# Vision transformer block with windowed attention and top-2 mixture of experts

A Trainium2 kernel in raw Bass, and a series of changes to it. Each change is traced through the code, then its result is given.

The kernel runs one transformer block over 64 images of 197 tokens, then a top-2 mixture of eight experts over batches of 384 sorted rows. In `attention_part` each engine runs its own program through `pipeline`: at trip t every stage works on image t minus that stage's delay, with eight trips unrolled at each end and a `Fori` loop between them. Sync loads patches, copies keys from `qk16` into the single block-diagonal buffer `k_diag`, and brings values through `v_dram` into two alternating `v_diag` buffers. PE forms scores and weighted values in PSUM, while vector, scalar and Pool split, normalise, copy and scatter. Order between the engines comes from hand-placed semaphores that count images, steps, matmul groups or DMA increments; `zero_mem` is raised by three of Pool's memsets, two of them at the start.

## The inputs

The reference program's inputs, by name, type and shape:

~~~text
x: float32 [64, 3, 224, 224]
L0_tok_W: float32 [192, 768]
L0_tok_b: float32 [192]
L0_tok_class_token: float32 [1, 192]
L0_tok_pos_embed: float32 [197, 192]
L0_attn_w_qkv: float32 [192, 576]
L0_attn_w_proj: float32 [192, 192]
L0_attn_b_proj: float32 [192]
L0_ffn_router_w: float32 [8, 192]
L0_ffn_w1: float32 [8, 192, 768]
L0_ffn_b1: float32 [8, 768]
L0_ffn_w2: float32 [8, 768, 192]
L0_ffn_b2: float32 [8, 192]
~~~

## The kernel

This version passes the check below. Parts that the changes do not touch are left out, as marked.

~~~python
from contextlib import ExitStack
import numpy as np
import concourse.bass as bass
from concourse import mybir
F32 = mybir.dt.float32
F16 = mybir.dt.float16
BF16 = mybir.dt.bfloat16
U16 = mybir.dt.uint16
U32 = mybir.dt.uint32
I32 = mybir.dt.int32
ALU = mybir.AluOpType
ACT = mybir.ActivationFunctionType
AX = mybir.AxisListType
IMGS, CHANS, SIDE, NPATCH = 64, 3, 224, 14
PATCH = SIDE // NPATCH
SEQ = NPATCH * NPATCH + 1
D = 192
DIN = CHANS * PATCH * PATCH
KIN = DIN // 128
HEADS, DH = 12, 16
REACH = 6
WINDOWS, QUERIES, KEYS = 7, 30, 42
SLOTS = 8
TRIO, QUADS = 3, 4
VKEYS, VCOLS = TRIO * KEYS, HEADS * (DH + 1)
ROWS = 100
SPAN = 2 * ROWS
TILE_ROWS = (ROWS, SEQ - ROWS)
QUERY_WIDTH = QUERIES * (WINDOWS - 1) + 32
KEY_WIDTH = QUERIES * (WINDOWS - 1) + KEYS
assert WINDOWS * QUERIES >= SEQ and QUERIES + 2 * REACH <= KEYS and TRIO * QUADS == HEADS
EXPERTS, FF = 8, 768
MF = FF // 128
WS = 64.0
EPS = 1e-5
MASKED = -1e30
CHOSEN = 2
TOKENS = IMGS * SEQ
NUMBER_AT = 2 * D
WEIGHT_AT = NUMBER_AT + 2
PAYLOAD = WEIGHT_AT + 2 * EXPERTS
BATCH = 384
PARTS = BATCH // 128
REGION = TOKENS + BATCH
SPARE = EXPERTS * REGION
BATCHES = (CHOSEN * TOKENS + EXPERTS * (BATCH - 1)) // BATCH
HEAD = (BATCHES - 2) % 4
HEAD += 4 * (HEAD < 3)
THIRD_UP, THIRD_SHIFT = 171, 9
assert PARTS == 3 and all(n * THIRD_UP >> THIRD_SHIFT == n // 3 for n in range((TOKENS + BATCH) // 128 + 1))
STEPS, COUNTS_READ = 25, 13
PART_AT = (0, 5, 11, COUNTS_READ, STEPS)
STACK = [list(range(128)), list(range(128, 192)) + list(range(64)), list(range(64, 192))]
PRODUCTS = [(0, 0, 0), (1, 1, 0), (2, 2, 0), (0, 0, 1), (1, 1, 1)]
def need(eng, sem, value):
    if not isinstance(value, int) or value > 0:
        eng.wait_ge(sem, value)
def need_apart(eng, sem, value, met):
    eng.wait_ge(*met)
    eng.wait_ge(sem, value)
def pipeline(eng, body):
    for t in range(8):
        body(t, t % 4, t // 4)
    with eng.Fori(2, IMGS // 4) as p:
        for k in range(4):
            body(4 * p + k, k, p)
    for t in range(IMGS, IMGS + 8):
        body(t, t % 4, t // 4)
def runs(t, behind):
    return not isinstance(t, int) or behind <= t < IMGS + behind
def images(n):
    return min(n, IMGS) if isinstance(n, int) else n
def groups(t, k, p, behind):
    return 2 * p + (k - behind) // 2, (k - behind) % 2 == 0 and runs(t, behind)
EARLY = 7
def expert_loaded(t):
    if isinstance(t, int):
        if 1 <= t <= EARLY:
            return t - 1
        if IMGS <= t < IMGS + EXPERTS - EARLY:
            return t - IMGS + EARLY
    return None
def vit_tower(nc, xt, w_embed, bias_tab, pos, w_qk, w_v, w_p, b_p, router, w1, b1, w2, b2,
              ident, band, above, numbers, token_no, fill, region_at, out):
    sorted_dram = nc.dram_tensor("sorted_scratch", (SPARE + BATCH, PAYLOAD), U16).ap()
    with ExitStack() as ctx:
        def sb(name, shape, dt):
            return ctx.enter_context(nc.sbuf_tensor(name, shape, dt))
# ... lines 89 to 91 left out
        b1s = sb("b1s", [128, EXPERTS, MF], F32)
        ones16 = sb("ones16", [128, 128], F16)
        batch_row = sb("batch_row", [1, BATCHES], I32)
        batch_expert = sb("batch_expert", [1, BATCHES], I32)
        attention_part(nc, xt, w_embed, bias_tab, pos, w_qk, w_v, w_p, b_p, router, w1, w2, b1, ident, band,
                       above, token_no, region_at, numbers, fill, ident16, w1s, w2s, b1s, ones16,
                       batch_row, batch_expert, sorted_dram, out)
        experts_part(nc, sorted_dram, batch_row, batch_expert, ident16, w1s, w2s, b1s, b2, out)
def attention_part(nc, xt, w_embed, bias_tab, pos, w_qk, w_v, w_p, b_p, router, w1, w2, b1, ident, band,
                   above, token_no, region_at, numbers, fill, ident16, w1s, w2s, b1s, ones16,
                   batch_row, batch_expert, sorted_dram, out):
    v_handle = nc.dram_tensor("v_scratch", (4, KEY_WIDTH, VCOLS), F32)
    v_dram = v_handle.ap()
    with ExitStack() as ctx:
        def sb(name, shape, dt):
            return ctx.enter_context(nc.sbuf_tensor(name, shape, dt))
        def pb(name, shape, dt):
            return ctx.enter_context(nc.psum_tensor(name, shape, dt))
        def sem(name):
            return ctx.enter_context(nc.semaphore(name))
# ... lines 112 to 115 left out
        tokens = sb("tokens", [ROWS, IMGS, 2], mybir.dt.int16)
        bandb = sb("bandb", [128, 2, KEYS], BF16)
        we = sb("we", [128, KIN, D], F32)
        tab = sb("tab", [ROWS, 2, D], F32)
# ... lines 120 to 125 left out
        wqk, wv, wp, wr = weights16.values()
        bp = sb("bp", [128, D], F16)
        carrier = sb("carrier", [32, 2], F32)
        half_pow = sb("half_pow", [128, 2], F32)
        eps = sb("eps", [128, 2], F32)
        MAP = [1, BATCHES, EXPERTS]
# ... lines 132 to 143 left out
        qk16 = [sb(f"qk16_{k}", [128, 2, 3, QUERY_WIDTH], F16) for k in range(2)]
        k_diag = sb("k_diag", [128, 2, HEADS, KEY_WIDTH], F16)
        v_rows = sb("v_rows", [ROWS, 2, HEADS, DH + 1], F32)
        v_diag = [sb(f"v_diag{k}", [VKEYS, WINDOWS, VCOLS], F32) for k in range(2)]
        prob = sb("prob", [128, 2, HEADS, KEYS], F32)
        flat = prob[:].rearrange("p n h c -> p (n h c)")
        late = stage1[:].rearrange("p a c -> p (a c)")
        above32, bandf = flat[:, 0:128], flat[:, 128:128 + 2 * KEYS].rearrange("p (n c) -> p n c", n=2)
        bp32 = flat[0:64, 256:256 + D]
        table_sizes = [BATCHES * EXPERTS] * 2 + [BATCHES] * 4 + [EXPERTS] * 4 + [EXPERTS + 1, EXPERTS]
        tables = [late[0:1, sum(table_sizes[:n]):sum(table_sizes[:n + 1])] for n in range(len(table_sizes))]
# ... lines 155 to 161 left out
        os_ = sb("os", [128, 2, 2 * D], F16)
        oT = sb("oT", [128, 3, SLOTS * QUERIES], F16)
        h2 = sb("h2", [ROWS, 2, D], F32)
        st2 = sb("st2", [ROWS, 2, 6], F32)
# ... lines 166 to 185 left out
        counts = mixed[0:ROWS, 2 * VCOLS:2 * VCOLS + 5 * EXPERTS].rearrange("p (n e) -> p n e", e=EXPERTS)
        names = ("first_in tab_set load_c zero_mem pad_set weights embedded h1_set stats1 aggr1 rstd1 normed1 hi1 lo1 turned1 xT_set qk_done "
                 "qk_hi_set qk_lo_set k_diag_set v_done v_set v_out norm_done o_hi_set "
                 "max_set scored shifted exp_set prob_turned p_set "
                 "o_lo_set o_turned oT_set proj_done h2_set stats2 aggr2 rstd2 normed2 hi2 lo2 den_set "
                 "pv_done var1 var2 setup1 setup2 turned2 xT2_set routed logit_set step weighed marks_set counted carried staged split_hi split_lo h2_out "
                 "later_in filled end_set table_step").split()
        s = {n: sem(n) for n in names}
        s_patch = [sem(f"patches_in{k}") for k in range(2)]
        s_vin = [sem(f"v_in{k}") for k in range(2)]
        s_sent = [sem(f"sent{k}") for k in range(4)]
        SENT = 16 * 2 * CHOSEN
        KDMA, VDMA = 16 * HEADS, 16 * TRIO
        def slot(n, c):
            return 4 * n + c < WINDOWS
        block = ctx.enter_context(nc.Block())
        @block.sync
        def _(sp):
            for dst, src in ((we[:], w_embed), (tab[:], bias_tab), (post[:], pos)):
                sp.dma_start(dst, src).then_inc(s["first_in"], 16)
            sp.dma_start(patches[0][:], xt[0:1].rearrange("a p k n -> p (a k) n")).then_inc(s_patch[0], 16)
            for dst, src in ((identf[:], ident), (bandf, band),
                             (weights32["wqk"], w_qk), (weights32["wv"], w_v),
                             (weights32["wp"], w_p), (weights32["wr"], router), (above32, above), (tokens[:], token_no)):
                sp.dma_start(dst, src).then_inc(s["load_c"], 16)
            sp.dma_start(region_end[0][:], region_at).then_inc(s["load_c"], 16)
            sp.wait_ge(s["zero_mem"], 1)
            for n, row in enumerate((0, 32)):
                sp.dma_start(bp32[row:row + 1, :], b_p).then_inc(s["setup1"], 16)
            sp.wait_ge(s["zero_mem"], 2)
            after = REACH + SPAN
            sp.dma_start(v_dram[:, 0:REACH, :].rearrange("a r c -> r a c"), v_diag[0][0:REACH, 0:4, :]).then_inc(s["pad_set"], 16)
            sp.dma_start(v_dram[:, after:KEY_WIDTH, :].rearrange("a r c -> r a c"), v_diag[0][0:KEY_WIDTH - after, 0:4, :]).then_inc(s["pad_set"], 16)
            def body(t, k, p):
                g, a = t - 1, t - 2
                if runs(t, 0) and not (isinstance(t, int) and t == 0):
                    need(sp, s["embedded"], t - 1)
                    src = xt[t:t + 1] if isinstance(t, int) else xt[bass.ds(t, 1)]
                    sp.dma_start(patches[k % 2][:], src.rearrange("a p k n -> p (a k) n")).then_inc(s_patch[k % 2], 16)
                if runs(t, 2):
                    if runs(t, 3):
                        sp.wait_ge(s["max_set"], 2 * a)
                    else:
                        sp.wait_ge(s["qk_lo_set"], a + 1)
                    for h in range(HEADS):
                        chunk, at = (1, DH * h) if h < 8 else (2, 64 + DH * (h - 8))
                        to = DH * (h % 8)
                        sp.dma_start(k_diag[to:to + DH, :, h, REACH:REACH + SPAN],
                                     qk16[k % 2][at:at + DH, :, chunk, 0:SPAN]).then_inc(s["k_diag_set"], 16)
                    sp.wait_ge(s["v_out"], 16 * (a + 1))
                    if isinstance(t, int) and t == 2:
                        sp.wait_ge(s["pad_set"], 32)
                    for r in range(TRIO):
                        src = bass.AP(v_handle, ((k - 2) % 4 * KEY_WIDTH) * VCOLS + r * QUADS * (DH + 1),
                                      [[VCOLS, KEYS], [QUERIES * VCOLS, WINDOWS], [1, QUADS * (DH + 1)]])
                        cols = slice(r * QUADS * (DH + 1), (r + 1) * QUADS * (DH + 1))
                        sp.dma_start(v_diag[k % 2][r * KEYS:(r + 1) * KEYS, :, cols], src).then_inc(s_vin[k % 2], 16)
                if runs(t, 1):
                    sp.wait_ge(s["v_set"], g + 1)
                    sp.dma_start(v_dram[(k - 1) % 4, REACH:REACH + SPAN, :].rearrange("(n p) c -> p n c", n=2),
                                 v_rows[:].rearrange("p n h d -> p n (h d)")).then_inc(s["v_out"], 16)
                if isinstance(t, int) and t == EARLY - 1:
                    sp.dma_start(b1s[:], b1).then_inc(s["later_in"], 16)
                if isinstance(t, int) and t == IMGS + 2:
                    sp.wait_ge(s["embedded"], IMGS)
                    sp.dma_start(fill_rows, fill).then_inc(s["later_in"], 16)
                if isinstance(t, int) and t == IMGS + 3:
                    sp.wait_ge(s["split_lo"], EXPERTS)
                    sp.dma_start(number, numbers).then_inc(s["later_in"], 16)
                    sp.dma_start(base, region_at[0:1, :]).then_inc(s["later_in"], 16)
            pipeline(sp, body)
            sp.wait_ge(s["zero_mem"], 3)
            sp.dma_start(out[TOKENS:TOKENS + BATCH, :].rearrange("(p r) c -> p (r c)", r=PARTS), zero_rows).then_inc(s["filled"], 16)
            sp.wait_ge(s["later_in"], 64)
            sp.dma_start(sorted_dram[SPARE:SPARE + BATCH, :].rearrange("(p r) c -> p r c", r=PARTS), fill_rows).then_inc(s["filled"], 16)
            sp.wait_ge(s["end_set"], 1)
            for e in range(EXPERTS):
                at = sp.value_load(end_i[0:1, e:e + 1], min_val=e * REGION, max_val=e * REGION + TOKENS)
                sp.dma_start(sorted_dram[bass.ds(at, BATCH), :].rearrange("(p r) c -> p r c", r=PARTS), fill_rows)\
                  .then_inc(s["filled"], 16)
            sp.wait_ge(s["filled"], 16 * (EXPERTS + 2))
        @block.gpsimd
        def _(pool):
            pool.memset(half_pow[:], -0.5)
            pool.memset(eps[:], EPS)
            pool.memset(bp32[:], 0.0)
            pool.memset(bp[:], 0.0).then_inc(s["zero_mem"], 1)
            pool.wait_ge(s["zero_mem"], 1)
            pool.memset(ones16[:], 1.0)
            pool.memset(carrier[:], 0.0).then_inc(s["carried"], 1)
            for e in range(EXPERTS):
                pool.memset(rank[:, e:e + 1], float(EXPERTS - e))
            for a in qk16:
                pool.memset(a[:], 0.0)
            for a in v_diag:
                pool.memset(a[:], 0.0)
            pool.memset(v_rows[:], WS)
            pool.memset(k_diag[:], 0.0).then_inc(s["zero_mem"], 1)
            def rsqrt(mv, rs, number, n_th):
                pool.wait_ge(s["aggr" + number], n_th)
                pool.tensor_tensor(mv[:, :, 1], mv[:, :, 1], eps[0:ROWS, :], ALU.add).then_inc(s["var" + number], 1)
                pool.wait_ge(s["var" + number], n_th)
                need(pool, s["normed" + number], n_th - 1)
                pool.tensor_tensor(rs[:], mv[:, :, 1], half_pow[0:ROWS, :], ALU.pow).then_inc(s["rstd" + number], 1)
            def body(t, k, p):
                f, c, d = t, t - 3, t - 4
                if runs(t, 4):
                    rsqrt(mv2, rs2, "2", d + 1)
                    pool.wait_ge(s["hi2"], d + 1)
                    dst = payload[:, 2 * k:2 * k + 2, :].bitcast(F16)
                    pool.tensor_tensor(dst[:, :, D:2 * D], xn2[:], dst[:, :, 0:D], ALU.subtract).then_inc(s["lo2"], 1)
                if isinstance(t, int) and t == IMGS + 2:
                    pool.wait_ge(s["embedded"], IMGS)
                    pool.memset(zero_rows, 0.0).then_inc(s["zero_mem"], 1)
                if runs(t, 0):
                    rsqrt(mv1, rs1, "1", f + 1)
                    pool.wait_ge(s["hi1"], f + 1)
                    need(pool, s["turned1"], f)
                    pool.tensor_tensor(xs1[:, :, D:], xn1[:], xs1[:, :, 0:D], ALU.subtract).then_inc(s["lo1"], 1)
                if runs(t, 3):
                    pool.wait_ge(s["o_hi_set"], c + 1)
                    need(pool, s["o_turned"], c)
                    pool.tensor_tensor(os_[:, :, D:], on[:], os_[:, :, 0:D], ALU.subtract).then_inc(s["o_lo_set"], 1)
                if runs(t, 7):
                    grp, gk = 2 * p + (k - 7) // 2, (k - 7) // 2 % 2
                    pool.wait_ge(s["step"], STEPS * (grp + 1))
                    pool.wait_ge(s["carried"], t - 6)
                    pool.tensor_tensor(carrier[:, 1:2], carrier[:, 0:1], carrier[:, 0:1], ALU.mult).then_inc(s["carried"], 1)
                    for n in range(2):
                        rows = TILE_ROWS[n]
                        for j in range(CHOSEN):
                            at = place[gk][0:rows, 2 * ((k - 7) % 2) + n, j:j + 1]
                            pool.indirect_dma_start(out=sorted_dram, out_offset=bass.IndirectOffsetOnAxis(ap=at, axis=0),
                                                    in_=payload[0:rows, 2 * ((k + 1) % 4) + n, :], in_offset=None).then_inc(s_sent[(k + 1) % 4], 16)
            pipeline(pool, body)
            for k in range(4):
                pool.wait_ge(s_sent[k], SENT * IMGS // 4)
        @block.scalar
        def _(act):
# ... lines 325 to 332 left out
            for row in (0, 32):
                act.mul(bp[row:row + 1, :], bp32[row:row + 1, :], WS).then_inc(s["weights"], 1)
            def pieces(bank):
                return bank[:].bitcast(F16)[:, 0:6 * ROWS].rearrange("p (n c r) -> p n c r", n=2, c=3)
            def body(t, k, p):
# ... lines 338 to 349 left out
                if runs(t, 4):
                    act.wait_ge(s["o_turned"], d + 1)
                    need(act, s["proj_done"], d)
                    act.copy(oT[:].rearrange("p c (x q) -> p c x q", q=QUERIES),
                             far[:].bitcast(F16)[:, 0:6 * 128].rearrange("p (c x r) -> p c x r", c=3, r=32)[:, :, :, 0:QUERIES]).then_inc(s["oT_set"], 1)
                if runs(t, 5):
                    act.wait_ge(s["turned2"], b + 1)
# ... lines 357 to 361 left out
                if runs(t, 5):
                    act.wait_ge(s["routed"], b + 1)
                    if k % 2:
                        need(act, s["marks_set"], groups(t, k, p, 5)[0])
                    at = 2 * ((k - 5) % 2)
                    act.mul(logit[:, at:at + 2, :], far[0:ROWS, 0:2 * EXPERTS].rearrange("p (n e) -> p n e", n=2), 1.0 / WS)\
                       .then_inc(s["logit_set"], 1)
                if runs(t, 1):
                    act.wait_ge(s["qk_done"], g + 1)
                    need(act, s["scored"], 2 * (g - 1))
                    act.copy(qk16[(k - 1) % 2][:, 0, :, 0:SPAN], qk[:, 0:3, 0:SPAN]).then_inc(s["qk_hi_set"], 1)
                    act.wait_ge(s["v_done"], g + 1)
                    need(act, s["v_out"], 16 * g)
                    if isinstance(t, int) and t == 1:
                        act.wait_ge(s["zero_mem"], 2)
                    act.copy(v_rows[:, :, :, 0:DH], token_bank[0:ROWS, 0:2 * D].rearrange("p (n x e) -> p n x e", n=2, e=DH)).then_inc(s["v_set"], 1)
                if runs(t, 3):
                    need(act, s["pv_done"], c)
                    for n in range(2):
                        act.wait_ge(s["prob_turned"], 2 * c + n + 1)
                        act.copy(pT[:, n].rearrange("p m q -> p (m q)"), scores[0:VKEYS, n, :]).then_inc(s["p_set"], 1)
                if runs(t, 4):
                    act.wait_ge(s["h2_set"], d + 1)
                    for n in range(2):
                        at, rows = d * SEQ + ROWS * n, TILE_ROWS[n]
                        to = out[at:at + rows, :] if isinstance(at, int) else out[bass.ds(at, rows), :]
                        act.dma_start(to, h2[0:rows, n, :]).then_inc(s["h2_out"], 16)
                    act.wait_ge(s["normed2"], d + 1)
# ... lines 390 to 410 left out
        def _(dve):
# ... lines 412 to 414 left out
            def statistics(h, st, mv, number, n_th):
                need(dve, s["rstd" + number], n_th - 1)
                for n in range(2):
                    ins = dve.bn_stats(st[:, n, :], h[:, n, :])
                ins.then_inc(s["stats" + number], 1)
                need_apart(dve, s["stats" + number], n_th, (s["first_in"], 48))
                for n in range(2):
                    ins = dve.bn_aggr(mv[:, n, :], st[:, n, :])
                ins.then_inc(s["aggr" + number], 1)
            def normalise(h, mv, rs, xn, number, n_th):
                dve.wait_ge(s["rstd" + number], n_th)
                need(dve, s["lo" + number], n_th - 1)
                for n in range(2):
                    ins = dve.tensor_scalar(xn[:, n, :], h[:, n, :], mv[:, n, 0:1], rs[:, n:n + 1], ALU.subtract, ALU.mult)
                ins.then_inc(s["normed" + number], 1)
            def over_experts(x):
                return x[:].unsqueeze(2).to_broadcast(T8)
            def route_steps(grp, gk, part):
                count = [PART_AT[part]]
                def then(ins):
                    count[0] += 1
                    ins.then_inc(s["step"], 1)
                    dve.wait_ge(s["step"], STEPS * grp + count[0])
                def choose(j):
                    then(dve.tensor_reduce(best[:], tmp[:], AX.X, ALU.max))
                    then(dve.tensor_tensor(chosen[j][:], tmp[:], over_experts(best), ALU.is_equal))
# ... lines 441 to 477 left out
            def body(t, k, p):
# ... lines 479 to 483 left out
                if runs(t, 1):
                    dve.wait_ge(s["qk_hi_set"], g + 1)
                    dve.tensor_tensor(qk16[(k - 1) % 2][:, 1, :, 0:SPAN], qk[:, 0:3, 0:SPAN], qk16[(k - 1) % 2][:, 0, :, 0:SPAN],
                                      ALU.subtract).then_inc(s["qk_lo_set"], 1)
                if runs(t, 4):
                    dve.wait_ge(s["proj_done"], d + 1)
# ... lines 490 to 519 left out
                if runs(t, 3):
                    dve.wait_ge(s["pv_done"], c + 1)
                    o = mixed[:, 0:2 * VCOLS].rearrange("p (n h e) -> p n h e", n=2, h=HEADS)
                    dve.reciprocal(rden[:], o[:, :, :, DH]).then_inc(s["den_set"], 1)
# ... lines 524 to 534 left out
                if runs(t, 2):
                    for n in range(2):
                        dve.wait_ge(s["scored"], 2 * a + n + 1)
                        dve.tensor_reduce(mx[:, n], scores[:, n, 0:HEADS * KEYS].rearrange("p (h c) -> p h c", c=KEYS), AX.X, ALU.max)\
                           .then_inc(s["max_set"], 1)
                    need(dve, s["prob_turned"], 2 * a)
                    for n in range(2):
                        dve.wait_ge(s["max_set"], 2 * a + n + 1)
                        dve.tensor_tensor(prob[:, n], scores[:, n, 0:HEADS * KEYS].rearrange("p (h c) -> p h c", c=KEYS),
                                          mx[:, n].unsqueeze(2).to_broadcast([128, HEADS, KEYS]), ALU.subtract).then_inc(s["shifted"], 1)
            pipeline(dve, body)
            last_end = region_end[IMGS // CHOSEN % 2]
# ... lines 547 to 549 left out
            def then(ins):
                steps[0] += 1
                ins.then_inc(s["table_step"], 1)
                dve.wait_ge(s["table_step"], steps[0])
# ... lines 554 to 567 left out
            then(dve.tensor_reduce(sums[0], passed, AX.X, ALU.add))
            then(dve.tensor_scalar(batch_expert[:], sums[0], float(EXPERTS - 1), None, ALU.min))
            then(dve.tensor_tensor(begun, begun, passed, ALU.subtract))
            then(dve.tensor_reduce(sums[1], begun, AX.X, ALU.add))
# ... lines 572 to 577 left out
        def _(pe):
            def turn(src, dst, place):
                rows = src.shape[0]
                for n in range(2):
                    for c in range(3):
                        at = place(n, c)
                        ins = pe.transpose(dst[:, at:at + rows], src[:, n, 128 * c:128 * c + 128], ident16[0:rows, 0:rows])
                return ins
            def body(t, k, p):
                f, g, a, c, d, b = (t - n for n in range(6))
                if isinstance(t, int) and t == 0:
                    pe.wait_ge(s["first_in"], 48)
                if isinstance(t, int) and t == 1:
                    pe.wait_ge(s["zero_mem"], 2)
                    pe.wait_ge(s["setup2"], 2)
                    pe.matmul(mixed[:, 0:2 * VCOLS].rearrange("p (n r) -> p n r", n=4), ones16[:],
                              ones16[:, 0:VCOLS // 2].unsqueeze(1).to_broadcast([128, 4, VCOLS // 2]), start=True, stop=True)
                def embed(n, part):
                    for x in part:
                        ins = pe.matmul(near[0:ROWS, n * D:n * D + D], patches[k % 2][:, x, n * ROWS:n * ROWS + ROWS],
                                        we[:, x, :], start=(x == 0), stop=(x == KIN - 1))
                    return ins
# ... lines 600 to 604 left out
                if counted:
                    pe.wait_ge(s["marks_set"], grp + 1)
                    pe.wait_ge(s["norm_done"], images(c))
                    for n in range(5):
                        for i in range(min(n + 1, 4)):
                            rows = TILE_ROWS[i % 2]
                            ins = pe.matmul(counts[:, n, :], (above16 if i == n else ones16)[0:rows, 0:ROWS], marks[0:rows, i, :],
                                            start=(i == 0), stop=(i == min(n, 3)))
                    ins.then_inc(s["counted"], 1)
                if runs(t, 1):
# ... lines 615 to 623 left out
                if runs(t, 5):
                    pe.wait_ge(s["lo2"], b + 1)
                    if runs(t, 1):
                        pe.wait_ge(s["xT_set"], g + 1)
                    else:
                        pe.wait_ge(s["v_set"], IMGS)
                        pe.wait_ge(s["xT2_set"], b)
# ... lines 631 to 633 left out
                if runs(t, 1):
                    pe.wait_ge(s["xT_set"], g + 1)
                    need(pe, s["qk_lo_set"], g)
                    for j in range(3):
                        for i, (x, w, half) in enumerate(PRODUCTS):
# ... lines 639 to 641 left out
                if runs(t, 5):
                    pe.wait_ge(s["xT2_set"], b + 1)
                    if runs(t, 4):
                        pe.wait_ge(s["oT_set"], d + 1)
                    else:
                        pe.wait_ge(s["h2_set"], IMGS)
                    for n in range(2):
# ... lines 649 to 665 left out
                if runs(t, 4):
                    pe.wait_ge(s["oT_set"], d + 1)
                    if runs(t, 5):
                        pe.wait_ge(s["logit_set"], b + 1)
                    for n in range(2):
                        dst = far[0:ROWS, n * D:n * D + D]
                        pe.matmul(dst, ones16[:, 0:ROWS], bp[:], start=True, stop=False)
                        for j, (x, w, half) in enumerate(PRODUCTS):
                            ins = pe.matmul(dst, oT[:, x, n * ROWS:n * ROWS + ROWS], wp[half][:, w, :], start=False, stop=(j == len(PRODUCTS) - 1))
                    ins.then_inc(s["proj_done"], 1)
                if runs(t, 0):
                    embed(1, range(KIN)).then_inc(s["embedded"], 1)
                if runs(t, 3):
                    pe.wait_ge(s["p_set"], 2 * (c + 1))
                    pe.wait_ge(s_vin[(k - 3) % 2], VDMA * ((k - 3) // 2 + 1 + 2 * p))
                    need(pe, s["norm_done"], c)
                    if counted:
                        pe.wait_ge(s["step"], STEPS * grp + COUNTS_READ)
                    for n in range(2):
                        for m in range(QUADS):
                            for w in range(4):
                                if slot(n, w):
                                    at = n * VCOLS + m * TRIO * (DH + 1)
                                    values = v_diag[(k - 3) % 2][:, 4 * n + w, :].rearrange("p (r m e) -> p r m e", r=TRIO, m=QUADS)[:, :, m, :]
                                    ins = pe.matmul(mixed[32 * w:32 * w + 32, at:at + TRIO * (DH + 1)].rearrange("p (r e) -> p r e", r=TRIO),
                                                    pT[:, n, m, 32 * w:32 * w + 32], values, start=True, stop=True)
                    ins.then_inc(s["pv_done"], 1)
                if runs(t, 2):
                    pe.wait_ge(s["k_diag_set"], KDMA * (a + 1))
                    for n in range(2):
                        pe.matmul(scores[:, n, 0:HEADS * KEYS].rearrange("p (h c) -> p h c", c=KEYS), identb[:],
                                  bandb[:, n, :].unsqueeze(1).to_broadcast([128, HEADS, KEYS]), start=True, stop=False)
                    for n in range(2):
                        for j, (of_q, of_k) in enumerate(((0, 0), (1, 0), (0, 1))):
                            for chunk, heads in ((0, slice(0, 8)), (2, slice(8, HEADS))):
                                for w in range(4):
                                    closes = j == 2 and chunk == 2
                                    if slot(n, w) or closes:
                                        at = QUERIES * min(4 * n + w, WINDOWS - 1)
                                        dst = scores[32 * w:32 * w + 32, n, heads.start * KEYS:heads.stop * KEYS]
                                        ins = pe.matmul(dst.rearrange("p (h c) -> p h c", c=KEYS), qk16[k % 2][:, of_q, chunk, at:at + 32],
                                                        k_diag[:, of_k, heads, at:at + KEYS], start=False, stop=closes)
                        ins.then_inc(s["scored"], 1)
            pipeline(pe, body)
def batch_pipeline(eng, body):
    for u in range(HEAD):
        body(u, u % 4, u // 4)
    with eng.Fori(0, (BATCHES - 2 - HEAD) // 4) as p:
        for k in range(HEAD, HEAD + 4):
            body(4 * p + k, k % 4, p + k // 4)
    for u in range(BATCHES - 2, BATCHES):
        body(u, u % 4, u // 4)
def experts_part(nc, sorted_dram, batch_row, batch_expert, ident16, w1s, w2s, b1s, b2, out):
    with ExitStack() as ctx:
        def sb(name, shape, dt):
            return ctx.enter_context(nc.sbuf_tensor(name, shape, dt))
        def pb(name, shape, dt):
            return ctx.enter_context(nc.psum_tensor(name, shape, dt))
        def sem(name):
            return ctx.enter_context(nc.semaphore(name))
        rows = [sb(f"rows{k}", [128, PARTS, PAYLOAD], U16) for k in range(4)]
        token = [sb(f"token{k}", [128, PARTS], U32) for k in range(4)]
        weight = [sb(f"weight{k}", [128, PARTS], F32) for k in range(4)]
        b2s = sb("b2s", [128, EXPERTS, D], F32)
        bias2 = [sb(f"bias2_{k}", [128, D], F32) for k in range(4)]
        bias = [sb(f"bias{k}", [128, MF], F32) for k in range(2)]
        xT = [sb(f"e_xT{k}", [128, PARTS, 3, 128], F16) for k in range(2)]
        act_out = sb("act_out", [128, MF, BATCH], F32)
        g_hi = [sb(f"g_hi{k}", [128, MF, BATCH], F16) for k in range(2)]
        g_lo = [sb(f"g_lo{k}", [128, MF, BATCH], F16) for k in range(2)]
        y = [sb(f"y{k}", [128, PARTS, D], F32) for k in range(2)]
        carrier = sb("e_carrier", [32, 2], F32)
        up = [pb(f"up{k}", [128, BATCH], F32) for k in range(3)]
        down = pb("down", [128, PARTS, 512], F32)
        turned = pb("turned", [128, 2, 512], F32)
        s = {n: sem("e_" + n) for n in "turned xT_set up_done gelu_done hi_done lo_done down_done y_set biased meta_set memory carried b2_in".split()}
        s_rows = [sem(f"e_rows{k}") for k in range(4)]
        s_sent = [sem(f"e_sent{k}") for k in range(2)]
        SENT = 16 * PARTS
        block = ctx.enter_context(nc.Block())
        def last(u, back=0):
            return isinstance(u, int) and u >= BATCHES - 1 - back
        def rows_in(eng, k, p):
            eng.wait_ge(s_rows[k], 16 * (p + 1))
        def expert_of(eng, u):
            at = batch_expert[0:1, u:u + 1] if isinstance(u, int) else batch_expert[0:1, bass.ds(u, 1)]
            return eng.value_load(at, min_val=0, max_val=EXPERTS - 1)
        @block.sync
        def _(sp):
            def load(u, k):
                at = batch_row[0:1, u:u + 1] if isinstance(u, int) else batch_row[0:1, bass.ds(u, 1)]
                row = sp.value_load(at, min_val=0, max_val=SPARE)
                sp.dma_start(rows[k][:], sorted_dram[bass.ds(row, BATCH), :].rearrange("(p r) c -> p r c", r=PARTS))\
                  .then_inc(s_rows[k], 16)
            load(0, 0)
            load(1, 1)
            sp.dma_start(b2s[:], b2.to_broadcast([128, EXPERTS, D])).then_inc(s["b2_in"], 16)
            def body(u, k, p):
                if not last(u, 1):
                    need(sp, s["turned"], u - 1)
                    need(sp, s["meta_set"], u - 1)
                    load(u + 2, (k + 2) % 4)
            batch_pipeline(sp, body)
        @block.gpsimd
        def _(pool):
            pool.memset(carrier[:], 0.0).then_inc(s["memory"], 1)
            pool.wait_ge(s["memory"], 1)
            def body(u, k, p):
                pool.wait_ge(s["y_set"], u + 1)
                need(pool, s_sent[1 - k % 2], SENT * (2 * p + (k + 1) // 2))
                need(pool, s["carried"], u)
                pool.tensor_tensor(carrier[:, 1:2], carrier[:, 0:1], carrier[:, 0:1], ALU.mult).then_inc(s["carried"], 1)
                for n in range(PARTS):
                    pool.indirect_dma_start(out=out, out_offset=bass.IndirectOffsetOnAxis(ap=token[k][:, n:n + 1], axis=0),
                                            in_=y[k % 2][:, n, :], in_offset=None, compute_op=ALU.add).then_inc(s_sent[k % 2], 16)
            batch_pipeline(pool, body)
            for k in range(2):
                pool.wait_ge(s_sent[k], SENT * ((BATCHES + 1 - k) // 2))
        @block.scalar
        def _(act):
            def take(u, k):
                act.wait_ge(s["turned"], u + 1)
                need(act, s["up_done"], MF * (u - 1))
                act.copy(xT[k % 2][:].rearrange("p n c r -> p (n c r)"), turned[:].rearrange("p b n -> p (b n)").bitcast(F16)[:, 0:3 * BATCH])\
                   .then_inc(s["xT_set"], 1)
            def gelu(u, k):
                act.wait_ge(s["meta_set"], u + 1)
                for m in range(MF):
                    act.wait_ge(s["up_done"], MF * u + m + 1)
                    need(act, s["lo_done"], MF // 2 * (u - 1) + m // 2 + 1)
                    act.activation(act_out[:, m, :], up[m % 3][:], ACT.Gelu, bias=bias[k % 2][:, m:m + 1], scale=1.0 / WS)\
                       .then_inc(s["gelu_done"], 1)
            take(0, 0)
            take(1, 1)
            gelu(0, 0)
            def body(u, k, p):
                if not last(u, 1):
                    take(u + 2, k + 2)
                if not last(u):
                    gelu(u + 1, k + 1)
            batch_pipeline(act, body)
        @block.vector
        def _(dve):
            def meta(u, k, p):
                e = expert_of(dve, u)
                rows_in(dve, k, p)
                need(dve, s["gelu_done"], MF * (u - 1))
                dve.tensor_scalar(bias[k % 2][:], b1s[:, bass.ds(e, 1), :].rearrange("p a m -> p (a m)"), 0.0, None, ALU.add)
                dve.tensor_scalar(bias2[k][:], b2s[:, bass.ds(e, 1), :].rearrange("p a d -> p (a d)"), WS, None, ALU.mult)
                dve.tensor_scalar(weight[k][:], rows[k][:, :, WEIGHT_AT:PAYLOAD].bitcast(F32)[:, :, bass.ds(e, 1)].rearrange("p n a -> p (n a)"),
                                  0.0, None, ALU.add)
                dve.tensor_copy(token[k][:], rows[k][:, :, NUMBER_AT:WEIGHT_AT].bitcast(U32).rearrange("p n a -> p (n a)"))\
                   .then_inc(s["meta_set"], 1)
            def split(u, k):
                for j in range(MF // 2):
                    m = slice(2 * j, 2 * j + 2)
                    dve.wait_ge(s["gelu_done"], MF * u + 2 * j + 2)
                    need(dve, s["down_done"], u - 1)
                    dve.tensor_copy(g_hi[k % 2][:, m, :], act_out[:, m, :]).then_inc(s["hi_done"], 1)
                    dve.wait_ge(s["hi_done"], MF // 2 * u + j + 1)
                    dve.tensor_tensor(g_lo[k % 2][:, m, :], act_out[:, m, :], g_hi[k % 2][:, m, :], ALU.subtract).then_inc(s["lo_done"], 1)
            dve.wait_ge(s["b2_in"], 16)
            meta(0, 0, 0)
            meta(1, 1, 0)
            split(0, 0)
            def body(u, k, p):
                if not last(u):
                    split(u + 1, k + 1)
                need(dve, s_sent[k % 2], SENT * (2 * p + k // 2))
                if not last(u, 1):
                    meta(u + 2, (k + 2) % 4, p + (k + 2) // 4)
                dve.wait_ge(s["down_done"], u + 1)
                wide = [128, PARTS, D]
                dst = y[k % 2][:]
                dve.tensor_tensor(dst, down[:, :, 0:D], bias2[k][:].unsqueeze(1).to_broadcast(wide), ALU.add).then_inc(s["biased"], 1)
                dve.wait_ge(s["biased"], u + 1)
                dve.tensor_tensor(dst, dst, weight[k][:].unsqueeze(2).to_broadcast(wide), ALU.mult).then_inc(s["y_set"], 1)
            batch_pipeline(dve, body)
        @block.tensor
        def _(pe):
            def turn(u, k, p):
                rows_in(pe, k, p)
                need(pe, s["xT_set"], u)
                for n in range(PARTS):
                    for c in range(3):
                        bank, at = (3 * n + c) // 8, (3 * n + c) % 8 * 128
                        ins = pe.transpose(turned[:, bank, :].bitcast(F16)[:, at:at + 128], rows[k][:, n, 128 * c:128 * c + 128].bitcast(F16), ident16[:])
                ins.then_inc(s["turned"], 1)
            def up_product(u, k, e):
                pe.wait_ge(s["xT_set"], u + 1)
                for m in range(MF):
                    need(pe, s["gelu_done"], MF * u + m - 2)
                    for j, (c, w, h) in enumerate(PRODUCTS):
                        ins = pe.matmul(up[m % 3][:], w1s[h][:, bass.ds(e, 1), w, 128 * m:128 * m + 128].rearrange("p a c -> p (a c)"),
                                        xT[k % 2][:, :, c, :], start=(j == 0), stop=(j == len(PRODUCTS) - 1))
                    ins.then_inc(s["up_done"], 1)
            def down_product(u, k, e):
                pe.wait_ge(s["lo_done"], MF // 2 * (u + 1))
                need(pe, s["biased"], u)
                for n in range(PARTS):
                    dst = down[:, n, 0:D]
                    cols = slice(128 * n, 128 * n + 128)
                    for m in range(MF):
                        high, low = (w2s[h][:, bass.ds(e, 1), m, :] for h in range(2))
                        pe.matmul(dst, g_hi[k % 2][:, m, cols], high, start=(m == 0), stop=False)
                        pe.matmul(dst, g_hi[k % 2][:, m, cols], low, start=False, stop=False)
                        ins = pe.matmul(dst, g_lo[k % 2][:, m, cols], high, start=False, stop=(m == MF - 1))
                ins.then_inc(s["down_done"], 1)
            turn(0, 0, 0)
            turn(1, 1, 0)
            up_product(0, 0, expert_of(pe, 0))
            def body(u, k, p):
                if not last(u, 1):
                    turn(u + 2, (k + 2) % 4, p + (k + 2) // 4)
                if not last(u):
                    up_product(u + 1, k + 1, expert_of(pe, u + 1))
                down_product(u, k, expert_of(pe, u))
            batch_pipeline(pe, body)
# ... lines 884 to 890 left out
    def two_tiles(a):
        a = np.concatenate([a, np.zeros((SPAN - SEQ, D), f)])
        return np.ascontiguousarray(a.reshape(2, ROWS, D).transpose(1, 0, 2))
    def stacked(w):
        return np.ascontiguousarray(np.asarray(w)[np.array(STACK)].transpose(1, 0, 2))
# ... lines 896 to 931 left out
def kernel(**inputs):
# ... lines 933 to 936 left out
    for name, a in lay_out(**inputs).items():
        a = np.ascontiguousarray(a)
        arrays[f"in_{name}"] = a
        args[name] = nc.dram_tensor(f"in_{name}", a.shape, mybir.dt.from_np(a.dtype), kind="ExternalInput").ap()
    args["out"] = nc.dram_tensor("out_0", (TOKENS + BATCH, D), F32, kind="ExternalOutput").ap()
# ... lines 942 to 945 left out
~~~

## The check

Each version is built for the chip and then run in the instruction-level simulator with its race detector on. The run must end, and the outputs must be finite and agree with the reference within bounds. A version can fail by a data race (a PSUM bank conflict among them), a semaphore race, a deadlock, NaN or inf, wrong values, a read of memory that it has not written, or a refusal by the build. The simulator fills memory that was never written with NaN and refuses most reads of bytes that still belong to an earlier tile.

## Change 1, to the kernel above

~~~diff
--- before.py
+++ after.py
@@ -223,10 +223,9 @@
                     src = xt[t:t + 1] if isinstance(t, int) else xt[bass.ds(t, 1)]
                     sp.dma_start(patches[k % 2][:], src.rearrange("a p k n -> p (a k) n")).then_inc(s_patch[k % 2], 16)
                 if runs(t, 2):
-                    if runs(t, 3):
-                        sp.wait_ge(s["max_set"], 2 * a)
-                    else:
-                        sp.wait_ge(s["qk_lo_set"], a + 1)
+                    split, read = a + 1, 2 * a
+                    sp.wait_ge(s["qk_lo_set"], split)
+                    need(sp, s["scored"], read)
                     for h in range(HEADS):
                         chunk, at = (1, DH * h) if h < 8 else (2, 64 + DH * (h - 8))
                         to = DH * (h % 8)
~~~

Before the copies into k_diag, sync now always waits for qk_lo_set and, from the second image on, for scored, instead of for max_set with qk_lo_set as the fallback. Two things are to be checked: whether every copy into k_diag follows both the split of its qk16 source and the last matmul reading k_diag, and whether each refill of v_diag follows the pv matmuls reading that buffer.

Sync writes image a's keys into the single `k_diag` at trip t = a + 2, reading both halves of `qk16[k % 2]`. Vector writes the low half behind its wait for `qk_hi_set` and raises `qk_lo_set` once per image, so a + 1 covers both halves of image a. The readers of `k_diag` are the score matmuls, which raise `scored` twice per image; 2 * a means that images 0 to a - 1 are scored. At a = 0 `need` emits nothing, no score matmul precedes, and sync's wait for `zero_mem` at 2 covers Pool's memset.

`v_diag[k % 2]` was last read for image a - 2, by the pv matmuls of PE's trip a + 1. Later in that trip come the scores of image a - 1, which bring `scored` to 2 * a. The Trainium skill (TensorE: Matmul & The Clock Gate) states that matmuls complete in program order, so that count covers the pv reads. The keys scored there were copied by sync at trip t - 1, so the count can be reached; the replaced wait on `max_set` at 2 * a already needed it, through vector's wait for `scored`.

Verdict: it passes the check.

Result: the version passed the check.

## Change 2, to the kernel above

~~~diff
--- before.py
+++ after.py
@@ -232,9 +232,11 @@
                         to = DH * (h % 8)
                         sp.dma_start(k_diag[to:to + DH, :, h, REACH:REACH + SPAN],
                                      qk16[k % 2][at:at + DH, :, chunk, 0:SPAN]).then_inc(s["k_diag_set"], 16)
-                    sp.wait_ge(s["v_out"], 16 * (a + 1))
+                    stored, read = 16 * (a + 1), a - 1
+                    sp.wait_ge(s["v_out"], stored)
                     if isinstance(t, int) and t == 2:
                         sp.wait_ge(s["pad_set"], 32)
+                    need(sp, s["pv_done"], read)
                     for r in range(TRIO):
                         src = bass.AP(v_handle, ((k - 2) % 4 * KEY_WIDTH) * VCOLS + r * QUADS * (DH + 1),
                                       [[VCOLS, KEYS], [QUERIES * VCOLS, WINDOWS], [1, QUADS * (DH + 1)]])
~~~

The change adds a sync wait on pv_done, at a - 1, before the loads into v_diag, and names the v_out count stored. Two things are to be checked: whether the count a - 1 matches the last pv matmuls that read v_diag[k % 2], and whether PE can reach that pv_done count without anything sync issues only after the new wait.

At trip t sync fills `v_diag[k % 2]` for image a = t - 2. There are two buffers, so the previous user of this one is image a - 2. The pv matmuls raise `pv_done` once per image, and images 0 to a - 2 make a - 1 increments. The count therefore includes exactly the last reader. For a = 0 and a = 1 `read` is -1 and 0, and `need` emits no wait; no pv matmul has read the buffer being filled, sync's wait for `zero_mem` at 2 covers Pool's memsets, and its wait for `pad_set` at 32 covers the pad copies out of `v_diag[0]`.

The pv matmuls of image a - 2 belong to PE's trip a + 1, which is t - 1, and use values that sync loaded at trip t - 2. Earlier in the same sync body stands `sp.wait_ge(s["max_set"], 2 * a)`. Vector reaches that count in its trip a + 1, after `dve.wait_ge(s["pv_done"], c + 1)` with c = a - 2. So `pv_done` already holds a - 1 when sync arrives, and the wait closes no circle.

Verdict: it passes the check.

Result: the version passed the check.

## Change 3, to the kernel above

~~~diff
--- before.py
+++ after.py
@@ -266,12 +266,11 @@
             sp.wait_ge(s["filled"], 16 * (EXPERTS + 2))
         @block.gpsimd
         def _(pool):
+            pool.memset(bp32[:], 0.0)
+            pool.memset(bp[:], 0.0).then_inc(s["zero_mem"], 1)
+            pool.memset(ones16[:], 1.0)
             pool.memset(half_pow[:], -0.5)
             pool.memset(eps[:], EPS)
-            pool.memset(bp32[:], 0.0)
-            pool.memset(bp[:], 0.0).then_inc(s["zero_mem"], 1)
-            pool.wait_ge(s["zero_mem"], 1)
-            pool.memset(ones16[:], 1.0)
             pool.memset(carrier[:], 0.0).then_inc(s["carried"], 1)
             for e in range(EXPERTS):
                 pool.memset(rank[:, e:e + 1], float(EXPERTS - e))
~~~

The change moves the bp32, bp and ones16 memsets ahead of those of half_pow and eps, and drops Pool's own wait on zero_mem. Two things are to be checked: whether zero_mem at 1 covers the memsets of bp32 and bp for every engine that writes them next, and whether the memsets of eps and half_pow are ordered before the reads in rsqrt.

`zero_mem` is still raised by bp's memset, with bp32's in front of it on a queue that each Q7 core works through in order. Sync copies rows into `bp32` behind `sp.wait_ge(s["zero_mem"], 1)`, and scalar's `act.mul` makes rows 0 and 32 of `bp` from them. A count of 1 covers both memsets.

The memset of `eps` now stands three places behind bp's, outside that count, and Pool no longer waits on it. At t = 0 `rsqrt` waits for `aggr1` at 1, raised after `bn_aggr` of image 0. The printed waits for `zero_mem` at 2 stand at t == 1 in PE and scalar, and in sync after the load of `patches[0]`. The add then reads `eps[0:ROWS, :]` with no wait that covers its memset. `half_pow` is safe, because its reader waits for `var1`, raised by that later Pool add.

The Trainium skill (GPSIMD Engine Reference) demands a wait where a core reads another core's partitions; here each reads its own, so the hazard described there does not arise. For the race detector the read is unordered.

Verdict: it fails with a data race.

Result: the version failed with a data race.

~~~text
RaceCondition: Single-core race (core 0)
READ(eps) without proper synchronization with prior op WRITE(eps) which is Pool instruction #9, but this READ is only synchronized with Pool instructions through #4.
Prior Instruction I-502 :  PL Memset out=[dt.float32@eps_set:[[2, 128], [1, 2]]] mode=Const constant=925353388 
Current Instruction I-519 :  PL TensorTensor wait:S[aggr1]>=1 out=[dt.float32@mv1_set+1:[[4, 100], [2, 2]]] in=[dt.float32@mv1_set+1:[[4, 100], [2, 2]], dt.float32@eps_set:[[2, 100], [1, 2]]] op=AluOpType.add  update:S[var1]++1
~~~

## Change 4, on top of change 1

~~~diff
--- before.py
+++ after.py
@@ -231,9 +231,11 @@
                         to = DH * (h % 8)
                         sp.dma_start(k_diag[to:to + DH, :, h, REACH:REACH + SPAN],
                                      qk16[k % 2][at:at + DH, :, chunk, 0:SPAN]).then_inc(s["k_diag_set"], 16)
-                    sp.wait_ge(s["v_out"], 16 * (a + 1))
+                    stored, read = 16 * (a + 1), a - 1
+                    sp.wait_ge(s["v_out"], stored)
                     if isinstance(t, int) and t == 2:
                         sp.wait_ge(s["pad_set"], 32)
+                    need(sp, s["pv_done"], read)
                     for r in range(TRIO):
                         src = bass.AP(v_handle, ((k - 2) % 4 * KEY_WIDTH) * VCOLS + r * QUADS * (DH + 1),
                                       [[VCOLS, KEYS], [QUERIES * VCOLS, WINDOWS], [1, QUADS * (DH + 1)]])
@@ -265,12 +267,11 @@
             sp.wait_ge(s["filled"], 16 * (EXPERTS + 2))
         @block.gpsimd
         def _(pool):
+            pool.memset(bp32[:], 0.0).then_inc(s["zero_mem"], 1)
+            pool.memset(bp[:], 0.0)
+            pool.memset(ones16[:], 1.0)
             pool.memset(half_pow[:], -0.5)
             pool.memset(eps[:], EPS)
-            pool.memset(bp32[:], 0.0)
-            pool.memset(bp[:], 0.0).then_inc(s["zero_mem"], 1)
-            pool.wait_ge(s["zero_mem"], 1)
-            pool.memset(ones16[:], 1.0)
             pool.memset(carrier[:], 0.0).then_inc(s["carried"], 1)
             for e in range(EXPERTS):
                 pool.memset(rank[:, e:e + 1], float(EXPERTS - e))
~~~

The change adds a sync wait on pv_done before the v_diag loads, reorders Pool's first memsets, moves the first zero_mem increment to bp32, and drops Pool's wait. Two things are to be checked: whether the pv_done count a - 1 is the right one and reachable at that point, and whether the memsets of bp, eps and half_pow are ordered before those buffers' next accesses.

The pv matmuls raise `pv_done` once per image, so a - 1 stands for images 0 to a - 2, and image a - 2 is the last to have read `v_diag[k % 2]`. By then sync has passed the wait for `scored` at 2 * a from the version it starts from. PE's trip a + 1 issues the pv matmuls of image a - 2 before the scores of image a - 1, and matmuls complete in program order. The count is right and already reached; for a = 0 and a = 1 no wait is emitted and none is owed.

On Pool the first `zero_mem` increment now belongs to bp32's memset, and bp's follows without one. Sync's wait for 1 lets the two row copies into `bp32` go, and `act.mul` writes rows 0 and 32 of `bp` from them. Nothing in that chain includes bp's memset, so the two writes of `bp` race.

The `eps` read in `rsqrt`, behind only `aggr1`, is a second fault. It comes after Pool's memsets through `k_diag` and image 0's statistics, so it is likely met later than scalar's setup. `half_pow` is covered by `var1`.

Verdict: it fails with a data race.

Result: the version failed with a data race.

~~~text
RaceCondition: Single-core race (core 0)
WRITE(bp) without proper synchronization with prior op WRITE(bp) which is Pool instruction #6, but this WRITE is only synchronized with Pool instructions through #5.
Prior Instruction I-522 :  PL Memset out=[dt.float16@bp_set:[[192, 128], [1, 192]]] mode=Const constant=0 
Current Instruction I-994 : ACT Activation wait:S[setup1]>=32 out=[dt.float16@bp_set:[[192, 1], [1, 192]]] in=[dt.float32@prob_set+256:[[1008, 1], [1, 192]], 0, 64, 0] func=ActivationFunctionType.Identity  update:S[weights]++1
~~~

## Change 5, on top of change 1

~~~diff
--- before.py
+++ after.py
@@ -265,12 +265,11 @@
             sp.wait_ge(s["filled"], 16 * (EXPERTS + 2))
         @block.gpsimd
         def _(pool):
+            pool.memset(bp32[:], 0.0).then_inc(s["zero_mem"], 1)
+            pool.memset(bp[:], 0.0)
+            pool.memset(ones16[:], 1.0)
             pool.memset(half_pow[:], -0.5)
             pool.memset(eps[:], EPS)
-            pool.memset(bp32[:], 0.0)
-            pool.memset(bp[:], 0.0).then_inc(s["zero_mem"], 1)
-            pool.wait_ge(s["zero_mem"], 1)
-            pool.memset(ones16[:], 1.0)
             pool.memset(carrier[:], 0.0).then_inc(s["carried"], 1)
             for e in range(EXPERTS):
                 pool.memset(rank[:, e:e + 1], float(EXPERTS - e))
~~~

The change puts the bp32, bp and ones16 memsets first on Pool, moves the first zero_mem increment from bp's memset to bp32's, and drops Pool's wait on it. Two things are to be checked: whether the memset of bp is ordered before scalar's act.mul writes its rows, and whether the memsets of eps and half_pow are ordered before rsqrt reads them.

`bp` is written at the start by Pool's memset of all 128 rows and then by scalar's `act.mul` on rows 0 and 32. Between them stands sync, which waits for `zero_mem` at 1, copies `b_p` into two rows of `bp32` and counts them in `setup1`; `act.mul` takes its input from those rows. The increment to 1 now sits on bp32's memset. The memset of `bp` is the next Pool instruction and raises nothing; the next increment of `zero_mem` is k_diag's, and scalar's printed wait for 2 is at t == 1. So `act.mul` may write its rows while the memset is still in flight, and a memset that lands second leaves zeros in place of the bias.

`half_pow` is read by the `pow` in `rsqrt` behind `var1`, an increment of a later Pool instruction, so it is ordered. `eps` is read one step earlier, behind `aggr1` alone, with Pool's wait gone: a second unordered access. It is likely met later, since it follows Pool's memsets through `k_diag` and image 0's `bn_aggr`, while scalar's write of `bp` belongs to its setup.

Verdict: it fails with a data race.

Result: the version failed with a data race.

~~~text
RaceCondition: Single-core race (core 0)
WRITE(bp) without proper synchronization with prior op WRITE(bp) which is Pool instruction #6, but this WRITE is only synchronized with Pool instructions through #5.
Prior Instruction I-510 :  PL Memset out=[dt.float16@bp_set:[[192, 128], [1, 192]]] mode=Const constant=0 
Current Instruction I-982 : ACT Activation wait:S[setup1]>=32 out=[dt.float16@bp_set:[[192, 1], [1, 192]]] in=[dt.float32@prob_set+256:[[1008, 1], [1, 192]], 0, 64, 0] func=ActivationFunctionType.Identity  update:S[weights]++1
~~~
